# A change to a kernel

A Trainium2 kernel in raw Bass. Each change is traced through the code before it is run; then its result is given, and at the end why.

## The inputs

From the reference program:

~~~python
kernel_name = 'mk_conv_seq_d1_conv_nhwc128_r2_d59a15'
~~~

The reference program's inputs, by name, type and shape:

~~~text
x: float32 [32, 32, 32, 64]
L0_conv_ln1_g: float32 [64]
L0_conv_ln1_b: float32 [64]
L0_conv_qkv_w: float32 [64, 192]
L0_conv_qkv_b: float32 [192]
L0_conv_proj_w: float32 [64, 64]
L0_conv_proj_b: float32 [64]
L0_conv_rpb: float32 [225, 4]
L0_conv_ln2_g: float32 [64]
L0_conv_ln2_b: float32 [64]
L0_conv_fc1_w: float32 [64, 256]
L0_conv_fc1_b: float32 [256]
L0_conv_fc2_w: float32 [256, 64]
L0_conv_fc2_b: float32 [64]
~~~

## The kernel

This version passes the check below. Parts that the changes do not touch are left out, as marked.

~~~python
from contextlib import ExitStack
import numpy as np
import concourse.bass as bass
from concourse import mybir
F32 = mybir.dt.float32
ACT = mybir.ActivationFunctionType
ALU = mybir.AluOpType
AXX = mybir.AxisListType.X
P = 128
BATCH, SIDE, C = 32, 32, 64
WIN, SHIFT, HEADS = 8, 4, 4
HD = C // HEADS
N = WIN * WIN
FF = 4 * C
GI = P // SIDE
GROUPS = BATCH // GI
ROW = SIDE * C
PIECE = WIN * C
PIECES = ROW // PIECE
QUADS = (SIDE // WIN) * GI
BANK = 512
IMG = 4 * P
EPS = 1e-5
NEG = -1e9
def rel_pos_index():
    at = np.stack(np.meshgrid(np.arange(WIN), np.arange(WIN), indexing="ij")).reshape(2, -1)
    rel = (at[:, :, None] - at[:, None, :]).transpose(1, 2, 0) + (WIN - 1)
    return rel[..., 0] * (2 * WIN - 1) + rel[..., 1]
def shift_masks():
    region = np.zeros((SIDE, SIDE), np.int32)
    parts = (slice(0, -WIN), slice(-WIN, -SHIFT), slice(-SHIFT, None))
    for a, hs in enumerate(parts):
        for b, ws in enumerate(parts):
            region[hs, ws] = 3 * a + b
    k = SIDE // WIN
    win = region.reshape(k, WIN, k, WIN).transpose(0, 2, 1, 3).reshape(k, k, N)
    out = np.zeros((2, N, 2, 2, N), np.float32)
    for v, wi in enumerate((0, k - 1)):
        for wj in range(k):
            differ = win[wi, wj][:, None] != win[wi, wj][None, :]
            out[wj % 2, :, v, wj // 2, :] = np.where(differ, NEG, 0.0)
    return out.reshape(P, 2 * P)
TR_LAG, PV_LAG, TAIL = 2, 3, 5
LN_SLOTS = {"sum": (0, 0, 1, 1), "centre": (1, 2, 3, 4), "square": (3, 4, 5, 6),
            "square_sum": (4, 5, 6, 7), "rstd": (5, 6, 7, 8), "scale": (8, 9, 10, 11)}
def ln_pieces(stage, s):
    return [i for i, at in enumerate(LN_SLOTS[stage]) if at == s]
def group_slots(last):
    return range(QUADS + TAIL if last else QUADS)
def at_lag(g, s, lag, first, last):
    q = s - lag
    if (q < 0 and first) or q >= QUADS:
        return None
    return q % QUADS, QUADS * g + q + 1
def count_of(g, s, lag):
    return (QUADS // 2) * g + (s - lag) // 2 + 1
def bank_tasks(first, last):
    k = QUADS // GI
    tasks = [(0, "VT", 0), (0, "K", 1), (1, "Q", 1), (2, "V", 1), (3, "VT", 1),
             (k, "K", 2), (k + 1, "Q", 2), (k + 2, "V", 2), (k + 3, "VT", 2), (k + 3, "PROJ", 0),
             (2 * k, "K", 3), (2 * k, "Q", 3), (2 * k + 1, "V", 3), (2 * k + 3, "VT", 3),
             (2 * k + 3, "PROJ", 1), (3 * k + 3, "PROJ", 2)]
    if not first:
        tasks += [(3, "PROJ", -1), (4, "YT", 0), (5, "YT", 1), (6, "YT", 2), (6, "YT", 3)]
    if not last:
        tasks += [(2 * k + 2, "XT", 0), (2 * k + 3, "XT", 1), (3 * k, "XT", 2), (3 * k, "XT", 3),
                  (3 * k + 1, "K", GI), (3 * k + 2, "Q", GI), (3 * k + 3, "V", GI)]
    else:
        tasks += [(QUADS + 3, "PROJ", 3)] + [(QUADS + 4, "YT", 4 + j) for j in range(4)]
    return sorted(tasks, key=lambda task: task[0])
FIRST_TASKS = [("XT", 0), ("XT", 1), ("XT", 2), ("XT", 3), ("K", 0), ("Q", 0), ("V", 0)]
GROUP_FILLS = len(bank_tasks(False, False)) // 2
FIRST_FILLS = (len(FIRST_TASKS) + len(bank_tasks(True, False))) // 2
ALL_FILLS = FIRST_FILLS + (GROUPS - 2) * GROUP_FILLS + len(bank_tasks(False, True)) // 2
assert len(bank_tasks(False, False)) % 2 == len(bank_tasks(False, True)) % 2 == 0
assert (len(FIRST_TASKS) + len(bank_tasks(True, False))) % 2 == 0
def tasks_of(g, first, last):
    start = len(FIRST_TASKS) if first else 0
    before = 0 if first else FIRST_FILLS + GROUP_FILLS * (g - 1)
    return [(s, kind, i, (start + t) % 2, before + (start + t) // 2)
            for t, (s, kind, i) in enumerate(bank_tasks(first, last))]
def places(g, first, last):
    if first:
        found = {task: (t % 2, t // 2) for t, task in enumerate(FIRST_TASKS)}
    else:
        before = FIRST_FILLS + GROUP_FILLS * (g - 2)
        found = {(kind, i % GI): (t % 2, before + t // 2)
                 for t, (_, kind, i) in enumerate(bank_tasks(False, False)) if i == GI}
    return found | {(kind, i): (b, n) for _, kind, i, b, n in tasks_of(g, first, last)}
PARAM_COLUMNS = [("wqkv", 3 * P), ("gain", 2), ("shift", 2), ("bqkv", 3), ("bf1", 2), ("bproj", 1),
                 ("bf2", 1), ("rpb", HEADS * N), ("mask", 2 * P), ("wproj", P), ("w1", 4 * P),
                 ("w2", 2 * C)]
def build(nc, x_d, params_d, out_d):
    with ExitStack() as ctx:
        def sb(name, *shape):
            return ctx.enter_context(nc.sbuf_tensor(name, [P, *shape], F32))
        def sem(name):
            return ctx.enter_context(nc.semaphore(name))
        bank = [ctx.enter_context(nc.psum_tensor(f"bank{i}", [P, BANK], F32)) for i in range(8)]
        x = sb("x", GROUPS * ROW)
        xn = sb("xn", ROW)
        xT = sb("xT", GI * IMG)
        yT = sb("yT", GI * IMG)
        qT = [sb(f"qT{i}", IMG) for i in range(2)]
        kT = [sb(f"kT{i}", IMG) for i in range(2)]
        vT = [sb(f"vT{i}", IMG) for i in range(2)]
        kX = [sb(f"kX{i}", 2 * HEADS, IMG) for i in range(2)]
        vX = [sb(f"vX{i}", 4 * 2 * HEADS, 2 * HD) for i in range(2)]
        probs = [sb(f"probs{i}", BANK) for i in range(4)]
        probsT = [sb(f"probsT{i}", BANK) for i in range(2)]
        oT = [sb(f"oT{i}", IMG) for i in range(2)]
        rT = [sb(f"rT{i}", P) for i in range(2)]
        recip = [sb(f"recip{i}", P) for i in range(4)]
        negmax = [sb(f"negmax{i}", 8) for i in range(4)]
# ... lines 115 to 123 left out
        eps = sb("eps", SIDE)
        inverse = [sb(f"inverse{i}", 2 * HEADS) for i in range(4)]
        ident = sb("ident", P)
        bias = [sb(f"bias{i}", BANK) for i in range(2)]
        params = sb("params", sum(width for _, width in PARAM_COLUMNS))
        def param(name):
            at = 0
            for other, width in PARAM_COLUMNS:
                if other == name:
                    return params[:, at:at + width]
                at += width
        wraw = param("wqkv").rearrange("q (t o) -> q t o", t=3)
        w1raw = param("w1").rearrange("q (t o) -> q t o", t=4)
        w2 = param("w2").rearrange("q (t o) -> q t o", t=2)
        wproj, rpb, mask = param("wproj"), param("rpb"), param("mask")
        gain, shift, bqkv_raw, bf1_raw = (param(k) for k in ("gain", "shift", "bqkv", "bf1"))
        bproj, bf2 = param("bproj"), param("bf2")
        wqkv = sb("wqkv", 3, P)
        w1 = sb("w1", 4, P)
        bqkv = sb("bqkv", 3)
        bf1 = sb("bf1", 2)
        xT2 = [sb(f"xT2_{i}", BANK) for i in range(2)]
        hidden = [sb(f"hidden{i}", 4, BANK) for i in range(1)] + [kX[1][:, 0:4, :]]
# ... lines 147 to 149 left out
        outs = bank[4:6]
        work = bank[6:8]
        x_loaded, params_in = sem("x_loaded"), sem("params_in")
        pool_ready, zeroed = sem("pool_ready"), sem("zeroed")
        params_ready, bias_made = sem("params_ready"), sem("bias_made")
        scores_ready = [sem(f"scores_ready{i}") for i in range(2)]
        scores_taken = [sem(f"scores_taken{i}") for i in range(2)]
        negmax_ready = sem("negmax_ready")
        shifted = sem("shifted")
# ... lines 159 to 165 left out
        outs_taken = [sem(f"outs_taken{i}") for i in range(2)]
        work_ready = [sem(f"work_ready{i}") for i in range(2)]
        work_taken = [sem(f"work_taken{i}") for i in range(2)]
        kX_loaded = [sem(f"kX_loaded{i}") for i in range(2)]
# ... lines 170 to 176 left out
        COPIES = SIDE // WIN * 2
        KX_DMAS = 2 * HEADS
        S = GROUPS * PIECES
# ... lines 180 to 203 left out
            def group(g, first, last, load_ahead):
                for s, kind, i, b, before in tasks_of(g, first, last):
                    if kind == "K":
                        sp.wait_ge(work_taken[b], before + 1)
                        spread_keys(i % 2)
                        if i == 1 and load_ahead:
                            sp.wait_ge(x_loaded, 16 * COPIES * (g + 2))
                            load(g + 2)
# ... lines 212 to 222 left out
        def _(pool):
# ... lines 224 to 237 left out
            def rstd(n, u, cols):
                pool.wait_ge(ln_sq, u)
                nc.gpsimd.tensor_tensor(stat_var[:, cols], stat_sq[:, cols], eps[:, cols], ALU.add)\
                  .then_inc(ln_var, 1)
                pool.wait_ge(ln_var, n + 1)
                nc.gpsimd.tensor_tensor(stat_rstd[:, cols], stat_var[:, cols], minus_half[:, cols],
                                        ALU.pow).then_inc(ln_rstd, 1)
                pool.wait_ge(ln_rstd, n + 1)
# ... lines 246 to 248 left out
            def scale(j):
                chunk = xn[:, j * PIECE:(j + 1) * PIECE].rearrange("q (a f) -> q a f", f=C)
                r = stat_rstd[:, j * WIN:(j + 1) * WIN].unsqueeze(2).to_broadcast([P, WIN, C])
                nc.gpsimd.tensor_tensor(chunk, chunk, r, ALU.mult).then_inc(xn_ready, 1)
# ... lines 253 to 268 left out
            def chunk_cols(j):
                return slice(j * WIN, (j + 1) * WIN)
# ... lines 271 to 273 left out
                centre_piece(0, i)
            for j in range(PIECES):
                rstd(j, j + 1, chunk_cols(j))
            def group(g, first, last):
                for s in range(QUADS):
                    pool.wait_ge(negmax_ready, QUADS * g + s + 1)
                    top = negmax[s % 4][:, :].unsqueeze(2).to_broadcast([P, 8, N])
                    e = probs[s % 4][:, :].rearrange("q (a m) -> q a m", m=N)
                    nc.gpsimd.tensor_tensor(e, e, top, ALU.add).then_inc(shifted, 1)
                    u = PIECES * (g + 1)
                    for i in ln_pieces("centre", s):
                        if last:
                            if i < 3:
                                centre2(i, i)
                            continue
                        if i == 0:
                            mean(g + 1, u + PIECES, every)
                        centre_piece(g + 1, i)
                    for j in ln_pieces("rstd", s):
                        if not last:
                            rstd(u + j, u + j + 1, chunk_cols(j))
                        elif j == 0:
                            rstd(u, u + 1, chunk_cols(0))
                    for j in ln_pieces("scale", s):
                        if not last or j == 0:
                            scale(j)
            group(0, True, False)
            with pool.Fori(1, GROUPS - 1) as g:
                group(g, False, False)
            group(GROUPS - 1, False, True)
            def scale2(s, r):
                rstd(S + s, S + s + 1, chunk_cols(r))
                scale(r)
# ... lines 307 to 316 left out
        def _(dve):
            def row_sum(src, cols, n, u):
                if not isinstance(n, int) or n:
                    dve.wait_ge(ln_mean, n)
                nc.vector.tensor_reduce(stat_sum[:, cols], src.rearrange("q (a f) -> q a f", f=C), AXX,
                                        ALU.add, negate=True).then_inc(ln_sum, 1)
            def square_sum(j, r, u):
                dve.wait_ge(ln_squares, u + 1)
                nc.vector.tensor_reduce(stat_sq[:, r * WIN:(r + 1) * WIN],
                                        squares[j % 2][:, :].rearrange("q (a f) -> q a f", f=C),
                                        AXX, ALU.add).then_inc(ln_sq, 1)
# ... lines 328 to 343 left out
            for v in range(2):
# ... lines 345 to 348 left out
                nc.vector.tensor_tensor(bias[v][:, :].rearrange("q (h p m) -> q h p m", h=HEADS, p=2),
                                        r, m, ALU.add).then_inc(bias_made, 1)
            for j in range(PIECES):
                square_sum(j, j, j)
            for j in range(PIECES):
                dve.wait_ge(ln_rstd, j + 1)
                chunk = xn[:, j * PIECE:(j + 1) * PIECE].rearrange("q (a f) -> q a f", f=C)
                r = stat_rstd[:, j * WIN:(j + 1) * WIN].unsqueeze(2).to_broadcast([P, WIN, C])
                nc.vector.tensor_tensor(chunk, chunk, r, ALU.mult).then_inc(xn_ready, 1)
            dve.wait_ge(bias_made, 2)
            def sum2(s, r):
                row_sum(x[:, bass.ds(s * PIECE, PIECE)], slice(r * WIN, (r + 1) * WIN),
                        GROUPS + (s - 3 if not isinstance(s, int) or s > 3 else 0), S + s)
            def group(g, first, last):
                tasks = tasks_of(g, first, last)
                for s in group_slots(last):
                    if s < QUADS:
# ... lines 366 to 375 left out
                    if at := at_lag(g, s, 1, first, last):
                        q, n = at
                        dve.wait_ge(probs_ready, n)
                        nc.vector.tensor_reduce(rowsum[q % 4][:, :],
                                                probs[q % 4][:, :].rearrange("q (a m) -> q a m", m=N),
                                                AXX, ALU.add).then_inc(sum_ready, 1)
                    if at := at_lag(g, s, PV_LAG, first, last):
                        q, n = at
                        b = q % 2
                        dve.wait_ge(rT_copied[b], count_of(g, s, PV_LAG))
                        nc.vector.tensor_tensor(oT[q // 4 % 2][:, q % 4 * P:(q % 4 + 1) * P],
                                                outs[b][:, 0:P], rT[b][:, :], ALU.mult)\
                          .then_inc(outs_taken[b], 1)
                    if at := at_lag(g, s, 1, first, last):
                        q, n = at
                        dve.wait_ge(sum_ready, n)
                        nc.vector.reciprocal(inverse[q % 4][:, :], rowsum[q % 4][:, :])\
                          .then_inc(inverse_ready, 1)
# ... lines 394 to 403 left out
                        if not last or j < 2:
                            square_sum(j, j, PIECES * (g + 1) + j)
                    for ts, kind, j, b, fill in tasks:
                        if ts != s or kind != "YT":
                            continue
                        dve.wait_ge(work_ready[b], fill + 1)
                        G = g if j >= 4 else g - 1
                        j %= 4
# ... lines 412 to 420 left out
                        for p, col in ((0, 2 * WIN), (1, 0)):
                            dst = x[:, bass.ds(G * ROW + col * C, SHIFT * C)]\
                                .rearrange("q (c f) -> q c f", f=C)
                            done = nc.vector.tensor_tensor(dst, src[:, :, p, :], dst, ALU.add)
                        done.then_inc(work_taken[b], 1)
            group(0, True, False)
            with dve.Fori(1, GROUPS - 1) as g:
                group(g, False, False)
            group(GROUPS - 1, False, True)
            for b in range(2):
                dve.wait_ge(work_taken[b], ALL_FILLS)
            def step(s, x_in, copy, add):
                if copy:
                    dve.wait_ge(xT2_ready, s + 2)
                    nc.vector.tensor_copy(xT2[(s + 1) % 2 if isinstance(s, int) else x_in][:, :],
                                          bank[0][:, :]).then_inc(xT2_copied, 1)
                if add:
                    dve.wait_ge(y2_ready, s - 1)
                    dst = x[:, bass.ds((s - 2) * PIECE, PIECE)]
                    nc.vector.tensor_tensor(dst, bank[6][:, :], dst, ALU.add).then_inc(out_ready, 1)
# ... lines 441 to 454 left out
        def _(act):
            def square(j, r, u, centred_u):
                act.wait_ge(ln_centred, centred_u)
                if not isinstance(u, int) or u >= 2:
                    act.wait_ge(ln_sq, u - 1)
                nc.scalar.activation(squares[j % 2][:, :], xn[:, r * PIECE:(r + 1) * PIECE], ACT.Square,
                                     scale=float(C) ** -0.5).then_inc(ln_squares, 1)
            def take(kind, i, b, fill):
                act.wait_ge(work_ready[b], fill + 1)
                src, par = work[b], i % 2
                if kind == "XT":
                    p, c0 = i // 2, i % 2 * 4
                    dst = xT[:, :].rearrange("q (i p r c) -> q p c i r", p=2, r=WIN, c=WIN)
                    done = nc.scalar.activation(
                        dst[:, p, c0:c0 + 4],
                        src[:, :].rearrange("q (c i r) -> q c i r", c=4, r=WIN), ACT.Copy)
                elif kind == "Q":
                    done = nc.scalar.activation(qT[par][:, :], src[:, :], ACT.Identity,
                                                bias=bqkv[:, 0:1], scale=float(HD) ** -0.5)
                elif kind == "K":
                    done = nc.scalar.activation(kT[par][:, :], src[:, :], ACT.Identity,
                                                bias=bqkv[:, 1:2])
                elif kind == "V":
                    done = nc.scalar.activation(vT[par][:, :], src[:, :], ACT.Identity,
                                                bias=bqkv[:, 2:3])
                elif kind == "VT":
                    for p in range(2):
                        half = slice(N * p, N * (p + 1))
                        done = nc.scalar.activation(
                            vX[par][half, :, HD * p:HD * (p + 1)],
                            src[half, :].rearrange("q (a d) -> q a d", d=HD), ACT.Copy)
                elif kind == "PROJ":
                    for w in range(2):
                        dst = yT[:, :].rearrange("q (w c i y r) -> q w i y r c", w=2, c=WIN, i=GI,
                                                 y=SIDE // WIN)
                        done = nc.scalar.activation(
                            dst[:, w, i],
                            src[:, :].rearrange("q (y w r c) -> q w y r c", y=SIDE // WIN, w=2,
                                                r=WIN)[:, w],
                            ACT.Identity, bias=bproj[:, 0:1])
                done.then_inc(work_taken[b], 1)
            act.wait_ge(params_in, 16)
            act.wait_ge(params_ready, 2)
            scale = float(HD) ** -0.5
            nc.scalar.activation(bqkv[:, 1:3], bank[0][:, 1:3], ACT.Copy).then_inc(params_ready, 1)
            nc.scalar.activation(bqkv[:, 0:1], bank[0][:, 0:1], ACT.Copy, scale=scale)\
              .then_inc(params_ready, 1)
            nc.scalar.activation(bf1[:, :], bank[0][:, 3:5], ACT.Copy).then_inc(params_ready, 1)
            for j in range(PIECES):
                square(j, j, j, PIECES if j == 3 else j + 2)
            for t, (kind, i) in enumerate(FIRST_TASKS):
                take(kind, i, t % 2, t // 2)
            def square2(s, r):
                square(r, r, S + s, S + s + 1)
            def group(g, first, last):
                tasks = tasks_of(g, first, last)
                for s in group_slots(last):
                    for ts, kind, i, b, fill in tasks:
                        if ts == s and kind not in ("YT", "PROJ"):
                            take(kind, i, b, fill)
                    if at := at_lag(g, s, 1, first, last):
                        q, n = at
                        act.wait_ge(shifted, n)
                        nc.scalar.activation(probs[q % 4][:, :], probs[q % 4][:, :], ACT.Exp)\
                          .then_inc(probs_ready, 1)
                    if at := at_lag(g, s, TR_LAG, first, last):
                        q, n = at
                        b = q % 2
                        act.wait_ge(trans_ready[b], count_of(g, s, TR_LAG))
                        nc.scalar.activation(probsT[b][:, :], trans[b][:, :], ACT.Copy)\
                          .then_inc(trans_copied[b], 1)
                        act.wait_ge(inverse_ready, n)
                        nc.scalar.activation(recip[q % 4][:, :].rearrange("q (a d) -> q a d", d=HD),
                                             inverse[q % 4][:, :].unsqueeze(2)
                                             .to_broadcast([P, 2 * HEADS, HD]), ACT.Copy)\
                          .then_inc(recip_ready, 1)
                    if at := at_lag(g, s, PV_LAG, first, last):
                        b = at[0] % 2
                        act.wait_ge(outs_ready[b], count_of(g, s, PV_LAG))
                        nc.scalar.activation(rT[b][:, :], outs[b][:, P:2 * P], ACT.Copy)\
                          .then_inc(rT_copied[b], 1)
                    for ts, kind, i, b, fill in tasks:
                        if ts == s and kind == "PROJ":
                            take(kind, i % GI, b, fill)
                    for j in ln_pieces("square", s):
                        if last:
                            if j < 2:
                                square2(j, j)
                            continue
                        square(j, j, PIECES * (g + 1) + j,
                               PIECES * (g + 1) + (PIECES if j == 3 else j + 2))
            group(0, True, False)
            with act.Fori(1, GROUPS - 1) as g:
                group(g, False, False)
            group(GROUPS - 1, False, True)
            def step(s, par, hid, copy):
                if hid:
                    for j in range(4):
                        act.wait_ge(fc1_ready, 4 * s + j + 1)
                        nc.scalar.activation(hidden[par][:, j, :], bank[1 + j][:, :],
                                             ACT.Gelu_apprx_tanh, bias=bf1[:, j % 2:j % 2 + 1])\
                          .then_inc(gelu_done, 1)
                if copy:
                    act.wait_ge(fc2_ready, s)
                    nc.scalar.activation(y2T[1 - par][:, :], bank[5][:, :], ACT.Identity,
                                         bias=bf2[:, 0:1]).then_inc(y2T_copied, 1)
# ... lines 561 to 573 left out
        def _(pe):
            def mm(out, lhsT, rhs, start=True, stop=True):
                return nc.tensor.matmul(out, lhsT, rhs, start=start, stop=stop)
            def fill(kind, i, b, before):
                if not isinstance(before, int) or before:
                    pe.wait_ge(work_taken[b], before)
                par, out = i % 2, work[b]
                if kind == "XT":
                    for k in range(4):
                        jj = 4 * i + k
                        done = nc.tensor.transpose(out[:, k * P:(k + 1) * P],
                                                   xn[:, jj * P:(jj + 1) * P], ident[:, :])
                elif kind in ("Q", "K", "V"):
                    done = mm(out[:, :], wqkv[:, "QKV".index(kind), :],
                              xT[:, i % GI * IMG:(i % GI + 1) * IMG])
                elif kind == "VT":
                    for k in range(4):
                        done = nc.tensor.transpose(out[:, k * P:(k + 1) * P],
                                                   vT[par][:, k * P:(k + 1) * P], ident[:, :])
                elif kind == "PROJ":
                    done = mm(out[:, :], wproj[:, :], oT[par][:, :])
                elif kind == "YT":
                    for k in range(4):
                        jj = 4 * (i % 4) + k
                        done = nc.tensor.transpose(out[:, k * P:(k + 1) * P],
                                                   yT[:, jj * P:(jj + 1) * P], ident[:, :])
                done.then_inc(work_ready[b], 1)
            pe.wait_ge(params_in, 16)
            pe.wait_ge(pool_ready, 2)
# ... lines 603 to 605 left out
            for t in range(2):
                mm(bank[0][:, 3 + t:4 + t], w1raw[:, t, :], shift[:, 1:2], stop=False)
                done = mm(bank[0][:, 3 + t:4 + t], ident[:, :], bf1_raw[:, t:t + 1], start=False)
            done.then_inc(params_ready, 1)
            pe.wait_ge(params_ready, 5)
            for t, (kind, i) in enumerate(FIRST_TASKS):
                if kind == "K":
                    pe.wait_ge(work_taken[1], t // 2)
                if kind == "XT":
                    pe.wait_ge(xn_ready, i + 1)
                fill(kind, i, t % 2, t // 2)
            pe.wait_ge(zeroed, 2)
            def group(g, first, last):
                tasks = tasks_of(g, first, last)
                place = places(g, first, last)
                def copied(kind, i):
                    b, before = place[kind, i]
                    pe.wait_ge(work_taken[b], before + 1)
                for s in group_slots(last):
                    if s < QUADS:
                        image, wi = divmod(s, 4)
                        par, b, before = image % 2, s % 2, (QUADS // 2) * g + s // 2
                        if wi == 0:
                            pe.wait_ge(kX_loaded[par], 16 * KX_DMAS * (2 * g + image // 2 + 1))
                            copied("Q", image)
                        pe.wait_ge(scores_taken[b], before + 1)
                        for p in range(2):
                            at = wi * P + p * N
                            for w in range(2):
                                out = scores[b][w * N:(w + 1) * N, :]\
                                    .rearrange("q (h p m) -> q p h m", h=HEADS, p=2)[:, p]
                                done = mm(out, qT[par][:, at:at + N],
                                          kX[par][:, HEADS * w:HEADS * (w + 1), at:at + N])
                        done.then_inc(scores_ready[b], 1)
                    for ts, kind, i, b, before in tasks:
                        if ts != s or kind in ("YT", "PROJ"):
                            continue
                        if kind == "VT":
                            copied("V", i)
                        if kind == "K" and i == GI:
                            copied("XT", 2)
                            copied("XT", 3)
                        if kind == "XT":
                            pe.wait_ge(xn_ready, PIECES * (g + 1) + i + 1)
                        fill(kind, i, b, before)
                    if at := at_lag(g, s, TR_LAG, first, last):
# ... lines 652 to 658 left out
                    if at := at_lag(g, s, PV_LAG, first, last):
                        q, n = at
                        image, wi = divmod(q, 4)
                        b, count = q % 2, count_of(g, s, PV_LAG)
                        if wi == 0:
                            copied("VT", image)
                        pe.wait_ge(trans_copied[b], count)
                        pe.wait_ge(outs_taken[b], count)
                        for w in range(2):
                            for h in range(HEADS):
# ... lines 669 to 672 left out
                        nc.tensor.transpose(outs[b][:, P:2 * P], recip[q % 4][:, :], ident[:, :])\
                          .then_inc(outs_ready[b], 1)
                    for ts, kind, i, b, before in tasks:
                        if ts != s or kind not in ("YT", "PROJ"):
                            continue
                        if kind == "PROJ":
                            pe.wait_ge(outs_taken[0], (QUADS // 2) * g + 2 * i + 3)
                            pe.wait_ge(outs_taken[1], (QUADS // 2) * g + 2 * i + 3)
                        elif i % 4 == 0:
                            copied("PROJ", -1 if i == 0 else GI - 1)
                        fill(kind, i, b, before)
            group(0, True, False)
            with pe.Fori(1, GROUPS - 1) as g:
                group(g, False, False)
            group(GROUPS - 1, False, True)
            for b in range(2):
                pe.wait_ge(scores_taken[b], S * 2 + 1)
                pe.wait_ge(trans_copied[b], S * 2)
                pe.wait_ge(outs_taken[b], S * 2 + 1)
                pe.wait_ge(work_taken[b], ALL_FILLS)
            def step(s, par, chunk, f1, xt, f2, y):
                if f1:
                    pe.wait_ge(xT2_copied, s + 1)
# ... lines 696 to 733 left out
def pack_params(ln1_g, ln1_b, qkv_w, qkv_b, proj_w, proj_b, rpb, ln2_g, ln2_b, fc1_w, fc1_b, fc2_w,
                fc2_b):
    def twice(a):
        return np.concatenate([a, a])
    wqkv = np.zeros((2, C, 3, 2, C), np.float32)
    w1 = np.zeros((2, C, 2, 2, P), np.float32)
    wproj = np.zeros((HEADS, 2, HD, 2, C), np.float32)
# ... lines 741 to 744 left out
    columns = {
        "wqkv": wqkv.reshape(P, 3 * P), "w1": w1.reshape(P, 4 * P), "wproj": wproj.reshape(P, P),
        "w2": fc2_w.reshape(2, P, C).transpose(1, 0, 2).reshape(P, 2 * C),
        "gain": twice(np.stack([ln1_g, ln2_g], 1)), "shift": twice(np.stack([ln1_b, ln2_b], 1)),
        "bqkv": twice(qkv_b.reshape(3, C).T), "bf1": fc1_b.reshape(2, P).T,
        "bproj": twice(proj_b[:, None]), "bf2": twice(fc2_b[:, None]),
        "rpb": twice(rpb[rel_pos_index()].transpose(0, 2, 1).reshape(N, HEADS * N)),
        "mask": shift_masks(),
    }
    return np.ascontiguousarray(np.concatenate([columns[name] for name, _ in PARAM_COLUMNS], 1))
def kernel(**inputs):
# ... lines 756 to 761 left out
    x_d = nc.dram_tensor("in_x", x.shape, F32, kind="ExternalInput").ap()
    params_d = nc.dram_tensor("in_params", params.shape, F32, kind="ExternalInput").ap()
    out_d = nc.dram_tensor("out", x.shape, F32, kind="ExternalOutput").ap()
# ... lines 765 to 768 left out
~~~

## The check

Each version is built for the chip and then run in the instruction-level simulator with its race detector on. The run must end, and the outputs must be finite and agree with the reference within bounds. A version can fail by a data race, a semaphore race, a deadlock, NaN or inf, wrong values, a read of memory that it has not written, or a refusal by the build. The simulator fills memory that was never written with NaN and refuses most reads of bytes that still belong to an earlier tile.

## Change 1, to the kernel above

~~~diff
--- before.py
+++ after.py
@@ -40,7 +40,7 @@
             differ = win[wi, wj][:, None] != win[wi, wj][None, :]
             out[wj % 2, :, v, wj // 2, :] = np.where(differ, NEG, 0.0)
     return out.reshape(P, 2 * P)
-TR_LAG, PV_LAG, TAIL = 2, 3, 5
+TR_LAG, PV_LAG, TAIL = 2, 3, 4
 LN_SLOTS = {"sum": (0, 0, 1, 1), "centre": (1, 2, 3, 4), "square": (3, 4, 5, 6),
             "square_sum": (4, 5, 6, 7), "rstd": (5, 6, 7, 8), "scale": (8, 9, 10, 11)}
 def ln_pieces(stage, s):
@@ -56,40 +56,43 @@
     return (QUADS // 2) * g + (s - lag) // 2 + 1
 def bank_tasks(first, last):
     k = QUADS // GI
-    tasks = [(0, "VT", 0), (0, "K", 1), (1, "Q", 1), (2, "V", 1), (3, "VT", 1),
-             (k, "K", 2), (k + 1, "Q", 2), (k + 2, "V", 2), (k + 3, "VT", 2), (k + 3, "PROJ", 0),
-             (2 * k, "K", 3), (2 * k, "Q", 3), (2 * k + 1, "V", 3), (2 * k + 3, "VT", 3),
-             (2 * k + 3, "PROJ", 1), (3 * k + 3, "PROJ", 2)]
+    tasks = [(0, "K", 1), (1, "Q", 1), (2, "V", 1), (k, "K", 2), (k + 1, "Q", 2), (k + 2, "V", 2),
+             (2 * k, "K", 3), (2 * k, "Q", 3), (2 * k + 1, "V", 3)]
     if not first:
-        tasks += [(3, "PROJ", -1), (4, "YT", 0), (5, "YT", 1), (6, "YT", 2), (6, "YT", 3)]
+        tasks += [(PV_LAG + j, "Y", j) for j in range(4)]
     if not last:
         tasks += [(2 * k + 2, "XT", 0), (2 * k + 3, "XT", 1), (3 * k, "XT", 2), (3 * k, "XT", 3),
                   (3 * k + 1, "K", GI), (3 * k + 2, "Q", GI), (3 * k + 3, "V", GI)]
     else:
-        tasks += [(QUADS + 3, "PROJ", 3)] + [(QUADS + 4, "YT", 4 + j) for j in range(4)]
+        tasks += [(QUADS + 3, "Y", 4 + j) for j in range(4)]
     return sorted(tasks, key=lambda task: task[0])
 FIRST_TASKS = [("XT", 0), ("XT", 1), ("XT", 2), ("XT", 3), ("K", 0), ("Q", 0), ("V", 0)]
-GROUP_FILLS = len(bank_tasks(False, False)) // 2
-FIRST_FILLS = (len(FIRST_TASKS) + len(bank_tasks(True, False))) // 2
-ALL_FILLS = FIRST_FILLS + (GROUPS - 2) * GROUP_FILLS + len(bank_tasks(False, True)) // 2
-assert len(bank_tasks(False, False)) % 2 == len(bank_tasks(False, True)) % 2 == 0
-assert (len(FIRST_TASKS) + len(bank_tasks(True, False))) % 2 == 0
+GROUP_TASKS = len(bank_tasks(False, False))
+BEFORE_GROUP_1 = len(FIRST_TASKS) + len(bank_tasks(True, False))
+ALL_TASKS = BEFORE_GROUP_1 + (GROUPS - 2) * GROUP_TASKS + len(bank_tasks(False, True))
+assert GROUP_TASKS % 2 == 0
+def place(task, groups=0):
+    return task % 2, GROUP_TASKS // 2 * groups + task // 2
 def tasks_of(g, first, last):
-    start = len(FIRST_TASKS) if first else 0
-    before = 0 if first else FIRST_FILLS + GROUP_FILLS * (g - 1)
-    return [(s, kind, i, (start + t) % 2, before + (start + t) // 2)
+    start, groups = (len(FIRST_TASKS), 0) if first else (BEFORE_GROUP_1, g - 1)
+    return [(s, kind, i, *place(start + t, groups))
             for t, (s, kind, i) in enumerate(bank_tasks(first, last))]
 def places(g, first, last):
     if first:
-        found = {task: (t % 2, t // 2) for t, task in enumerate(FIRST_TASKS)}
+        found = {task: place(t) for t, task in enumerate(FIRST_TASKS)}
     else:
-        before = FIRST_FILLS + GROUP_FILLS * (g - 2)
-        found = {(kind, i % GI): (t % 2, before + t // 2)
+        found = {(kind, i % GI): place(BEFORE_GROUP_1 - GROUP_TASKS + t, g - 1)
                  for t, (_, kind, i) in enumerate(bank_tasks(False, False)) if i == GI}
     return found | {(kind, i): (b, n) for _, kind, i, b, n in tasks_of(g, first, last)}
-PARAM_COLUMNS = [("wqkv", 3 * P), ("gain", 2), ("shift", 2), ("bqkv", 3), ("bf1", 2), ("bproj", 1),
+def over_groups(engine, group):
+    group(0, 0, True, False)
+    with engine.Fori(0, GROUPS // 2 - 1) as k:
+        for par in (1, 0):
+            group(2 * k + 2 - par, par, False, False)
+    group(GROUPS - 1, 1, False, True)
+PARAM_COLUMNS = [("wqkv", 3 * P), ("gain", 2), ("shift", 2), ("bqkv", 3), ("bf1", 2), ("bproj", C),
                  ("bf2", 1), ("rpb", HEADS * N), ("mask", 2 * P), ("wproj", P), ("w1", 4 * P),
-                 ("w2", 2 * C)]
+                 ("w2", 2 * C), ("proj", C)]
 def build(nc, x_d, params_d, out_d):
     with ExitStack() as ctx:
         def sb(name, *shape):
@@ -100,15 +103,13 @@
         x = sb("x", GROUPS * ROW)
         xn = sb("xn", ROW)
         xT = sb("xT", GI * IMG)
-        yT = sb("yT", GI * IMG)
         qT = [sb(f"qT{i}", IMG) for i in range(2)]
         kT = [sb(f"kT{i}", IMG) for i in range(2)]
-        vT = [sb(f"vT{i}", IMG) for i in range(2)]
         kX = [sb(f"kX{i}", 2 * HEADS, IMG) for i in range(2)]
         vX = [sb(f"vX{i}", 4 * 2 * HEADS, 2 * HD) for i in range(2)]
         probs = [sb(f"probs{i}", BANK) for i in range(4)]
         probsT = [sb(f"probsT{i}", BANK) for i in range(2)]
-        oT = [sb(f"oT{i}", IMG) for i in range(2)]
+        oT = [sb(f"oT{i}", GI * IMG) for i in range(2)]
         rT = [sb(f"rT{i}", P) for i in range(2)]
         recip = [sb(f"recip{i}", P) for i in range(4)]
         negmax = [sb(f"negmax{i}", 8) for i in range(4)]
@@ -124,6 +125,8 @@
         eps = sb("eps", SIDE)
         inverse = [sb(f"inverse{i}", 2 * HEADS) for i in range(4)]
         ident = sb("ident", P)
+        v_bias = sb("v_bias", P)
+        y_bias = sb("y_bias", C)
         bias = [sb(f"bias{i}", BANK) for i in range(2)]
         params = sb("params", sum(width for _, width in PARAM_COLUMNS))
         def param(name):
@@ -137,10 +140,10 @@
         w2 = param("w2").rearrange("q (t o) -> q t o", t=2)
         wproj, rpb, mask = param("wproj"), param("rpb"), param("mask")
         gain, shift, bqkv_raw, bf1_raw = (param(k) for k in ("gain", "shift", "bqkv", "bf1"))
-        bproj, bf2 = param("bproj"), param("bf2")
+        bproj, bf2, proj = param("bproj"), param("bf2"), param("proj")
         wqkv = sb("wqkv", 3, P)
         w1 = sb("w1", 4, P)
-        bqkv = sb("bqkv", 3)
+        bqkv = sb("bqkv", 2)
         bf1 = sb("bf1", 2)
         xT2 = [sb(f"xT2_{i}", BANK) for i in range(2)]
         hidden = [sb(f"hidden{i}", 4, BANK) for i in range(1)] + [kX[1][:, 0:4, :]]
@@ -152,6 +155,7 @@
         x_loaded, params_in = sem("x_loaded"), sem("params_in")
         pool_ready, zeroed = sem("pool_ready"), sem("zeroed")
         params_ready, bias_made = sem("params_ready"), sem("bias_made")
+        y_bias_summed, y_bias_made = sem("y_bias_summed"), sem("y_bias_made")
         scores_ready = [sem(f"scores_ready{i}") for i in range(2)]
         scores_taken = [sem(f"scores_taken{i}") for i in range(2)]
         negmax_ready = sem("negmax_ready")
@@ -274,8 +278,16 @@
                 centre_piece(0, i)
             for j in range(PIECES):
                 rstd(j, j + 1, chunk_cols(j))
-            def group(g, first, last):
+            def add_y_bias(g, i):
+                piece = x[:, bass.ds(g * ROW + i * PIECE, PIECE)].rearrange("q (a f) -> q a f", f=C)
+                nc.gpsimd.tensor_tensor(piece, piece, y_bias[:, :].unsqueeze(1)
+                                        .to_broadcast([P, WIN, C]), ALU.add)
+            def group(g, par, first, last):
                 for s in range(QUADS):
+                    if s >= QUADS - PIECES:
+                        if first and s == QUADS - PIECES:
+                            pool.wait_ge(y_bias_made, 1)
+                        add_y_bias(g, s - (QUADS - PIECES))
                     pool.wait_ge(negmax_ready, QUADS * g + s + 1)
                     top = negmax[s % 4][:, :].unsqueeze(2).to_broadcast([P, 8, N])
                     e = probs[s % 4][:, :].rearrange("q (a m) -> q a m", m=N)
@@ -297,10 +309,7 @@
                     for j in ln_pieces("scale", s):
                         if not last or j == 0:
                             scale(j)
-            group(0, True, False)
-            with pool.Fori(1, GROUPS - 1) as g:
-                group(g, False, False)
-            group(GROUPS - 1, False, True)
+            over_groups(pool, group)
             def scale2(s, r):
                 rstd(S + s, S + s + 1, chunk_cols(r))
                 scale(r)
@@ -350,6 +359,9 @@
                                         r, m, ALU.add).then_inc(bias_made, 1)
             for j in range(PIECES):
                 square_sum(j, j, j)
+            dve.wait_ge(y_bias_summed, 1)
+            nc.vector.tensor_tensor(y_bias[:, :], outs[1][:, 0:C], bproj[:, :], ALU.add)\
+              .then_inc(y_bias_made, 1)
             for j in range(PIECES):
                 dve.wait_ge(ln_rstd, j + 1)
                 chunk = xn[:, j * PIECE:(j + 1) * PIECE].rearrange("q (a f) -> q a f", f=C)
@@ -359,7 +371,7 @@
             def sum2(s, r):
                 row_sum(x[:, bass.ds(s * PIECE, PIECE)], slice(r * WIN, (r + 1) * WIN),
                         GROUPS + (s - 3 if not isinstance(s, int) or s > 3 else 0), S + s)
-            def group(g, first, last):
+            def group(g, par, first, last):
                 tasks = tasks_of(g, first, last)
                 for s in group_slots(last):
                     if s < QUADS:
@@ -383,8 +395,12 @@
                         q, n = at
                         b = q % 2
                         dve.wait_ge(rT_copied[b], count_of(g, s, PV_LAG))
-                        nc.vector.tensor_tensor(oT[q // 4 % 2][:, q % 4 * P:(q % 4 + 1) * P],
-                                                outs[b][:, 0:P], rT[b][:, :], ALU.mult)\
+                        own = par if s < QUADS + PV_LAG and q == s - PV_LAG else 1 - par
+                        dst = oT[own][:, :].rearrange("q (w c i y r) -> q i y w r c", w=2, c=WIN,
+                                                      i=GI, y=SIDE // WIN)[:, q // 4, q % 4]
+                        o, r = (t[:, 0:P].rearrange("q (w r c) -> q w r c", w=2, r=WIN)
+                                for t in (outs[b], rT[b]))
+                        nc.vector.tensor_tensor(dst, o, r, ALU.mult)\
                           .then_inc(outs_taken[b], 1)
                     if at := at_lag(g, s, 1, first, last):
                         q, n = at
@@ -404,7 +420,7 @@
                         if not last or j < 2:
                             square_sum(j, j, PIECES * (g + 1) + j)
                     for ts, kind, j, b, fill in tasks:
-                        if ts != s or kind != "YT":
+                        if ts != s or kind != "Y":
                             continue
                         dve.wait_ge(work_ready[b], fill + 1)
                         G = g if j >= 4 else g - 1
@@ -423,12 +439,9 @@
                                 .rearrange("q (c f) -> q c f", f=C)
                             done = nc.vector.tensor_tensor(dst, src[:, :, p, :], dst, ALU.add)
                         done.then_inc(work_taken[b], 1)
-            group(0, True, False)
-            with dve.Fori(1, GROUPS - 1) as g:
-                group(g, False, False)
-            group(GROUPS - 1, False, True)
+            over_groups(dve, group)
             for b in range(2):
-                dve.wait_ge(work_taken[b], ALL_FILLS)
+                dve.wait_ge(work_taken[b], (ALL_TASKS + 1 - b) // 2)
             def step(s, x_in, copy, add):
                 if copy:
                     dve.wait_ge(xT2_ready, s + 2)
@@ -475,28 +488,18 @@
                     done = nc.scalar.activation(kT[par][:, :], src[:, :], ACT.Identity,
                                                 bias=bqkv[:, 1:2])
                 elif kind == "V":
-                    done = nc.scalar.activation(vT[par][:, :], src[:, :], ACT.Identity,
-                                                bias=bqkv[:, 2:3])
-                elif kind == "VT":
                     for p in range(2):
                         half = slice(N * p, N * (p + 1))
                         done = nc.scalar.activation(
                             vX[par][half, :, HD * p:HD * (p + 1)],
                             src[half, :].rearrange("q (a d) -> q a d", d=HD), ACT.Copy)
-                elif kind == "PROJ":
-                    for w in range(2):
-                        dst = yT[:, :].rearrange("q (w c i y r) -> q w i y r c", w=2, c=WIN, i=GI,
-                                                 y=SIDE // WIN)
-                        done = nc.scalar.activation(
-                            dst[:, w, i],
-                            src[:, :].rearrange("q (y w r c) -> q w y r c", y=SIDE // WIN, w=2,
-                                                r=WIN)[:, w],
-                            ACT.Identity, bias=bproj[:, 0:1])
                 done.then_inc(work_taken[b], 1)
             act.wait_ge(params_in, 16)
             act.wait_ge(params_ready, 2)
             scale = float(HD) ** -0.5
-            nc.scalar.activation(bqkv[:, 1:3], bank[0][:, 1:3], ACT.Copy).then_inc(params_ready, 1)
+            nc.scalar.activation(bqkv[:, 1:2], bank[0][:, 1:2], ACT.Copy).then_inc(params_ready, 1)
+            nc.scalar.activation(v_bias[:, :], bank[0][:, 2:3].to_broadcast([P, P]), ACT.Copy)\
+              .then_inc(params_ready, 1)
             nc.scalar.activation(bqkv[:, 0:1], bank[0][:, 0:1], ACT.Copy, scale=scale)\
               .then_inc(params_ready, 1)
             nc.scalar.activation(bf1[:, :], bank[0][:, 3:5], ACT.Copy).then_inc(params_ready, 1)
@@ -506,11 +509,11 @@
                 take(kind, i, t % 2, t // 2)
             def square2(s, r):
                 square(r, r, S + s, S + s + 1)
-            def group(g, first, last):
+            def group(g, par, first, last):
                 tasks = tasks_of(g, first, last)
                 for s in group_slots(last):
                     for ts, kind, i, b, fill in tasks:
-                        if ts == s and kind not in ("YT", "PROJ"):
+                        if ts == s and kind != "Y":
                             take(kind, i, b, fill)
                     if at := at_lag(g, s, 1, first, last):
                         q, n = at
@@ -533,9 +536,6 @@
                         act.wait_ge(outs_ready[b], count_of(g, s, PV_LAG))
                         nc.scalar.activation(rT[b][:, :], outs[b][:, P:2 * P], ACT.Copy)\
                           .then_inc(rT_copied[b], 1)
-                    for ts, kind, i, b, fill in tasks:
-                        if ts == s and kind == "PROJ":
-                            take(kind, i % GI, b, fill)
                     for j in ln_pieces("square", s):
                         if last:
                             if j < 2:
@@ -543,10 +543,7 @@
                             continue
                         square(j, j, PIECES * (g + 1) + j,
                                PIECES * (g + 1) + (PIECES if j == 3 else j + 2))
-            group(0, True, False)
-            with act.Fori(1, GROUPS - 1) as g:
-                group(g, False, False)
-            group(GROUPS - 1, False, True)
+            over_groups(act, group)
             def step(s, par, hid, copy):
                 if hid:
                     for j in range(4):
@@ -574,29 +571,27 @@
         def _(pe):
             def mm(out, lhsT, rhs, start=True, stop=True):
                 return nc.tensor.matmul(out, lhsT, rhs, start=start, stop=stop)
-            def fill(kind, i, b, before):
+            def fill(kind, i, b, before, group_par=0):
                 if not isinstance(before, int) or before:
                     pe.wait_ge(work_taken[b], before)
-                par, out = i % 2, work[b]
+                out = work[b]
                 if kind == "XT":
                     for k in range(4):
                         jj = 4 * i + k
                         done = nc.tensor.transpose(out[:, k * P:(k + 1) * P],
                                                    xn[:, jj * P:(jj + 1) * P], ident[:, :])
-                elif kind in ("Q", "K", "V"):
+                elif kind in ("Q", "K"):
                     done = mm(out[:, :], wqkv[:, "QKV".index(kind), :],
                               xT[:, i % GI * IMG:(i % GI + 1) * IMG])
-                elif kind == "VT":
+                elif kind == "V":
                     for k in range(4):
-                        done = nc.tensor.transpose(out[:, k * P:(k + 1) * P],
-                                                   vT[par][:, k * P:(k + 1) * P], ident[:, :])
-                elif kind == "PROJ":
-                    done = mm(out[:, :], wproj[:, :], oT[par][:, :])
-                elif kind == "YT":
+                        at = i % GI * IMG + k * P
+                        done = mm(out[:, k * P:(k + 1) * P], xT[:, at:at + P], wqkv[:, 2, :])
+                elif kind == "Y":
                     for k in range(4):
                         jj = 4 * (i % 4) + k
-                        done = nc.tensor.transpose(out[:, k * P:(k + 1) * P],
-                                                   yT[:, jj * P:(jj + 1) * P], ident[:, :])
+                        done = mm(out[:, k * P:(k + 1) * P], oT[group_par][:, jj * P:(jj + 1) * P],
+                                  wproj[:, :])
                 done.then_inc(work_ready[b], 1)
             pe.wait_ge(params_in, 16)
             pe.wait_ge(pool_ready, 2)
@@ -607,7 +602,8 @@
                 mm(bank[0][:, 3 + t:4 + t], w1raw[:, t, :], shift[:, 1:2], stop=False)
                 done = mm(bank[0][:, 3 + t:4 + t], ident[:, :], bf1_raw[:, t:t + 1], start=False)
             done.then_inc(params_ready, 1)
-            pe.wait_ge(params_ready, 5)
+            pe.wait_ge(params_ready, 6)
+            mm(outs[1][:, 0:C], v_bias[:, :], proj[:, :]).then_inc(y_bias_summed, 1)
             for t, (kind, i) in enumerate(FIRST_TASKS):
                 if kind == "K":
                     pe.wait_ge(work_taken[1], t // 2)
@@ -615,18 +611,19 @@
                     pe.wait_ge(xn_ready, i + 1)
                 fill(kind, i, t % 2, t // 2)
             pe.wait_ge(zeroed, 2)
-            def group(g, first, last):
+            pe.wait_ge(y_bias_made, 1)
+            def group(g, par, first, last):
                 tasks = tasks_of(g, first, last)
-                place = places(g, first, last)
+                at_place = places(g, first, last)
                 def copied(kind, i):
-                    b, before = place[kind, i]
+                    b, before = at_place[kind, i]
                     pe.wait_ge(work_taken[b], before + 1)
                 for s in group_slots(last):
                     if s < QUADS:
                         image, wi = divmod(s, 4)
-                        par, b, before = image % 2, s % 2, (QUADS // 2) * g + s // 2
+                        two, b, before = image % 2, s % 2, (QUADS // 2) * g + s // 2
                         if wi == 0:
-                            pe.wait_ge(kX_loaded[par], 16 * KX_DMAS * (2 * g + image // 2 + 1))
+                            pe.wait_ge(kX_loaded[two], 16 * KX_DMAS * (2 * g + image // 2 + 1))
                             copied("Q", image)
                         pe.wait_ge(scores_taken[b], before + 1)
                         for p in range(2):
@@ -634,14 +631,12 @@
                             for w in range(2):
                                 out = scores[b][w * N:(w + 1) * N, :]\
                                     .rearrange("q (h p m) -> q p h m", h=HEADS, p=2)[:, p]
-                                done = mm(out, qT[par][:, at:at + N],
-                                          kX[par][:, HEADS * w:HEADS * (w + 1), at:at + N])
+                                done = mm(out, qT[two][:, at:at + N],
+                                          kX[two][:, HEADS * w:HEADS * (w + 1), at:at + N])
                         done.then_inc(scores_ready[b], 1)
                     for ts, kind, i, b, before in tasks:
-                        if ts != s or kind in ("YT", "PROJ"):
+                        if ts != s or kind == "Y":
                             continue
-                        if kind == "VT":
-                            copied("V", i)
                         if kind == "K" and i == GI:
                             copied("XT", 2)
                             copied("XT", 3)
@@ -661,7 +656,7 @@
                         image, wi = divmod(q, 4)
                         b, count = q % 2, count_of(g, s, PV_LAG)
                         if wi == 0:
-                            copied("VT", image)
+                            copied("V", image)
                         pe.wait_ge(trans_copied[b], count)
                         pe.wait_ge(outs_taken[b], count)
                         for w in range(2):
@@ -673,23 +668,18 @@
                         nc.tensor.transpose(outs[b][:, P:2 * P], recip[q % 4][:, :], ident[:, :])\
                           .then_inc(outs_ready[b], 1)
                     for ts, kind, i, b, before in tasks:
-                        if ts != s or kind not in ("YT", "PROJ"):
+                        if ts != s or kind != "Y":
                             continue
-                        if kind == "PROJ":
-                            pe.wait_ge(outs_taken[0], (QUADS // 2) * g + 2 * i + 3)
-                            pe.wait_ge(outs_taken[1], (QUADS // 2) * g + 2 * i + 3)
-                        elif i % 4 == 0:
-                            copied("PROJ", -1 if i == 0 else GI - 1)
-                        fill(kind, i, b, before)
-            group(0, True, False)
-            with pe.Fori(1, GROUPS - 1) as g:
-                group(g, False, False)
-            group(GROUPS - 1, False, True)
+                        if i % 4 == 0:
+                            for o in range(2):
+                                pe.wait_ge(outs_taken[o], (QUADS // 2) * (g + i // 4) + 1)
+                        fill(kind, i, b, before, par if i >= 4 else 1 - par)
+            over_groups(pe, group)
             for b in range(2):
                 pe.wait_ge(scores_taken[b], S * 2 + 1)
                 pe.wait_ge(trans_copied[b], S * 2)
                 pe.wait_ge(outs_taken[b], S * 2 + 1)
-                pe.wait_ge(work_taken[b], ALL_FILLS)
+                pe.wait_ge(work_taken[b], (ALL_TASKS + 1 - b) // 2)
             def step(s, par, chunk, f1, xt, f2, y):
                 if f1:
                     pe.wait_ge(xT2_copied, s + 1)
@@ -747,9 +737,9 @@
         "w2": fc2_w.reshape(2, P, C).transpose(1, 0, 2).reshape(P, 2 * C),
         "gain": twice(np.stack([ln1_g, ln2_g], 1)), "shift": twice(np.stack([ln1_b, ln2_b], 1)),
         "bqkv": twice(qkv_b.reshape(3, C).T), "bf1": fc1_b.reshape(2, P).T,
-        "bproj": twice(proj_b[:, None]), "bf2": twice(fc2_b[:, None]),
+        "bproj": np.tile(proj_b, (P, 1)), "bf2": twice(fc2_b[:, None]),
         "rpb": twice(rpb[rel_pos_index()].transpose(0, 2, 1).reshape(N, HEADS * N)),
-        "mask": shift_masks(),
+        "mask": shift_masks(), "proj": np.concatenate([proj_w, np.zeros((C, C), np.float32)]),
     }
     return np.ascontiguousarray(np.concatenate([columns[name] for name, _ in PARAM_COLUMNS], 1))
 def kernel(**inputs):
~~~

### Trace

1. Hunks in order.
- `TAIL` 5→4: slots of the last group.
- `bank_tasks`: VT, PROJ and YT removed, `Y` added at `PV_LAG + j` and `QUADS + 3`; fill counters rebuilt through `place`.
- `over_groups`: two groups per loop trip, parity `par`.
- `bproj` widened to C; `proj` added to params.
- `yT`, `vT` removed; `oT` becomes two buffers of GI*IMG; `v_bias`, `y_bias`, and semaphores `y_bias_summed`, `y_bias_made` added.
- Pool: `add_y_bias` on `x` in slots 12..15.
- DVE: makes `y_bias` from `outs[1]`; `oT` written in permuted layout; Y evacuated.
- ACT: V evacuated straight into `vX[par]`; `v_bias` written; PROJ gone.
- PE: V is `xT.T @ wqkv`; Y is `oT.T @ wproj`; waits reworked, `params_ready` 6.
- Host packing of `bproj`, `proj`.

2. Constants: GI=4, GROUPS=8, QUADS=16, k=4. A middle group has 9+4+7=20 tasks, the first 9+7=16, the last 9+4+4=17. BEFORE_GROUP_1 = 7+16 = 23 and ALL_TASKS = 23+120+17 = 160. For global task T, `place` gives bank T%2 and T//2 earlier fills, correct also for an odd start. The final waits ask 80 on each bank, and 80 occur. This closes.

3. Does `places` find the previous group's V? For g=1 it uses 23-20+t with t=17,18,19, giving 20,21,22. In the first group K, Q, V of GI are t=13..15, giving 7+13=20 to 22. They agree. For g=7 the same formula adds 10 per group. It closes on `place(BEFORE_GROUP_1 - GROUP_TASKS + t, g-1)`.

4. `over_groups`: Fori k=0,1,2 gives g=2k+1 with par 1 and g=2k+2 with par 0, so groups 1..6; the last is 7 with par 1. Parity is g%2 throughout.

5. Is `oT` complete before Y reads it? The initial value of outs_taken must be 1, since PE waits count 1 for q=0. After all of group g-1 each semaphore is 8g+1, and PE waits `(QUADS // 2) * (g + i // 4) + 1` = 8g+1 for i=0. In the last group i=4 waits 8(g+1)+1 at slot 19, after q=15 at slot 18. `own` is 1-par for slots 0..2 (q=13..15 against s-3 negative), par otherwise. DVE rewrites that buffer only after taking Y0..Y3 itself. No fault.

6. Bank order within a slot: at slot 4 the sorted list has K2 then Y1; PE issues non-Y first, then Y. Slots 5 and 6 match likewise. Every fill waits `work_taken[b]`, so ACT and DVE increments of one bank's semaphore alternate in order.

7. `y_bias`: PE matmul into `outs[1]` increments y_bias_summed after params_ready 6. Contributions: the earlier target 5 had three ACT increments, now four, hence 6. DVE reads one PSUM operand, which is legal, then increments y_bias_made; Pool waits for it in group 0 and PE waits before the groups, so outs[1] is not refilled early. `add_y_bias` on x[g] has no increment, but the `shifted` increment follows on the same Pool queue before the DVE Y add of group g+1. The partition split is the same for both Pool instructions. Whether a later increment proves the earlier write landed is not stated outright by the Trainium skill; this stays a small doubt.

8. Now the removed VT. Before, `vX[par]` was written at VT slots 0, 3, 7, 11. Now the `V` branch of `take` writes `vX[par][half, ...]` at the old V slots: V1 at 2, V2 at k+2=6, V3 at 2k+1=9, V of the next group at 15. Only two vX buffers exist, par = i%2. Who still reads them? PV of quad q runs at slot q+3 on PE, image q//4. The exact PV matmul lines are partly left out, but `copied("V", image)` at wi==0 shows image's vX is used for q=4·image..4·image+3.
- Image 0: quads 0..3, slots 3..6, vX[0].
- Image 1: quads 4..7, slots 7..10, vX[1].
- Image 2: slots 11..14, vX[0].
- Image 3: slots 15, then 0..2 of the next group, vX[1].

The old slots 3, 7, 11 each lay just after the last reader. The new ones need testing.

9. Group 0, slot 6. PE order: scores for s=6, `fill("V", 2, ...)` with increment of work_ready, then TR of q=4, then PV of q=3, reading vX[0] for image 0. ACT at slot 6 begins with `take("V", 2)`, whose wait is `act.wait_ge(work_ready[b], fill + 1)`, met by the fill, and then writes vX[0]. Does anything hold ACT until PV q=3 ends? The work_ready increment comes from the fill, issued before that PV. ACT waited for outs_ready only up to q=2 in slot 5; its wait for q=3 comes later in slot 6, after the take. Does anything hold PE's read before ACT's write? PE waits trans_copied[1] for q=3, given by ACT in slot 5 (lag 2), and outs_taken[1] from q=1. Neither follows the take. The write of vX[0] by ACT and its read by PE are unordered in both directions. As the Trainium skill's overview says, engines run in parallel and synchronize only through semaphores.

10. Slot 9 of group 0. V3 overwrites vX[1], whose image 1 quads q=6 (slot 9) and q=7 (slot 10) are pending. PV q=7 waits trans_copied for q=7, which ACT issues in slot 9 after `take("V", 3)`. So q=7 multiplies image 3's V on every schedule: wrong values as well. From group 1 on, slot 2 likewise has V1 writing vX[1] against q=15 of the previous group.

11. Slot 15: V of the next group writes vX[0], last read by q=11 at slot 14, whose PV precedes the slot-15 fill on PE. That place is sound. The only protection ever was the fill's position behind the PVs on PE; moving the evacuation from VT to V slots lost it at slots 2, 6 and 9.

12. No wait cycle was found: PE never waits at slot 6 or 9 on something behind the take in a loop. `xT` is still safe: ACT's XT0 take at slot 10 follows its V3 take, which required the V3 matmuls to be done.

13. Weighing: the unordered access to vX[0] in group 0, slot 6 is met first, before the certain wrong data of slot 9, and with a race detector on it exists on every schedule. The forecast is a data race between ACT's write of vX and PE's PV read, with wrong values as the next candidate.

Verdict before the run: it fails with a data race (chance of passing: 3 in 100).

### Result

The version failed with a data race.

~~~text
RaceCondition: Single-core race (core 0)
WRITE(vX0) without proper synchronization with prior op READ(vX0) which is PE instruction #121, but this WRITE is only synchronized with PE instructions through #116.
Prior Instruction I-3694 :  PE Matmult wait:S[outs_taken1]>=2 out=[dt.float32@bank5_set:[[512, 32], [1, 64]]] in=[dt.float32@probsT1_set:[[512, 128], [1, 64]], dt.float32@vX0_set+768:[[1024, 128], [1, 32]]] start_tensor_calc=True stop_tensor_calc=True tile_size=(128, 32) tile_position=(0, 0) 
Current Instruction I-2485 : ACT Activation wait:S[work_ready0]>=7 out=[dt.float32@vX0_set:[[1024, 64], [32, 32], [1, 16]]] in=[dt.float32@bank6_set:[[512, 64], [1, 512]], 0, 1, 0] func=ActivationFunctionType.Copy 
~~~

## Trying a fix

Step 9 found this fault: the activation waiting `work_ready0` for 7 is V2's evacuation, and PE #121, with `outs_taken1` at 2 and offset 768, is quad 3's PV. V1, V2 and V3 need slots 3, 7 and 11; V3 must still precede XT0, which overwrites `xT`.

~~~diff
--- before.py
+++ after.py
@@ -57,10 +57,10 @@
 def bank_tasks(first, last):
     k = QUADS // GI
-    tasks = [(0, "K", 1), (1, "Q", 1), (2, "V", 1), (k, "K", 2), (k + 1, "Q", 2), (k + 2, "V", 2),
-             (2 * k, "K", 3), (2 * k, "Q", 3), (2 * k + 1, "V", 3)]
+    tasks = [(0, "K", 1), (1, "Q", 1), (3, "V", 1), (k, "K", 2), (k + 1, "Q", 2), (k + 3, "V", 2),
+             (2 * k, "K", 3), (2 * k, "Q", 3), (2 * k + 3, "V", 3)]
     if not first:
         tasks += [(PV_LAG + j, "Y", j) for j in range(4)]
     if not last:
-        tasks += [(2 * k + 2, "XT", 0), (2 * k + 3, "XT", 1), (3 * k, "XT", 2), (3 * k, "XT", 3),
+        tasks += [(2 * k + 3, "XT", 0), (2 * k + 3, "XT", 1), (3 * k, "XT", 2), (3 * k, "XT", 3),
                   (3 * k + 1, "K", GI), (3 * k + 2, "Q", GI), (3 * k + 3, "V", GI)]
     else:
~~~

Each V fill now follows the last PV on its `vX` buffer, at slots 2, 6 and 10, so `work_ready` orders ACT's write. The stable sort keeps V3 before XT0 at slot 11. Task counts and the final K, Q, V places stay. Three fills at slot 11 make XT1 wait for V3's take, which ACT performs first, so no cycle appears. The left-out zeroing of `vX` and the new `y_bias` path remain the risk. Chance of passing: 83 in 100.

The patched version passed the check.

The run confirms that the race is gone with the moves of V1, V2, V3 and XT0 together; the patched version was not run on a chip. The patch cures the fault. It gives up placing V1 and V2 one slot earlier, V3 two and XT0 one. No run tested the `XT` move alone, but with V3 at slot 11 and XT0 at slot 10 `xT` could be overwritten before V3 reads it, since nothing orders ACT's XT0 write against that read.

## Why change 1 failed

Of its own engine's compute work, a semaphore covers only what was issued before the increment; the message counts PE that way. The TensorE page of the Trainium skill says that matmuls complete in program order, so a fill behind the last reader covers it. Before the change the VT fill at `k + 3` stood there. A chip would be harmed too: at slot 9 image 3's V replaces image 1's before quad 7 reads it (not run).

The trace in hindsight. The forecast was right. Step 9 decided it and names exactly the pair in the message. Step 10 recounts correctly: quad 7's `trans_copied` comes after `take("V", 3)` in slot 9. The patched version has neither the slot 9 nor the slot 2 fault.

Step 11 is false in "The only protection ever". Before the change ACT had also waited in slot 6 on `outs_ready` for quad 3, which PE raises after that PV, before its VT take in slot 7. In the failing version `take("V", 2)` stands in slot 6 ahead of that wait, so this cover was lost as well.

Step 6 is false in "alternate in order": in group 1 of the failing version, bank 0 receives Y0, Y1, Y2 and Y3 in a row, all taken by DVE. What orders them is the fill's wait on `work_taken[b]`.

Step 7's doubt about `add_y_bias` is settled for the simulator only, since the patched version keeps those lines and passes. The PV matmul's own lines were left out; the message confirms that it reads `vX0`.

To carry over. When the write of a buffer moves earlier, for instance because a stage is removed, list the buffer's last reader slot by slot and check that some wait the writer passes before the new write counts an increment ordered after that reader; also check that moving it back does not let its own input be overwritten.
